# A change to a kernel

A Trainium2 kernel in Tile. Each change is traced through the code before it is run; then its result is given, and at the end why.

## The kernel

This version passes the check below. Lines that stand in the diff are not repeated here, as marked.

~~~python
# ... lines 1 to 3 stand in the diff
from concourse import mybir
from concourse.masks import make_identity
# ... lines 6 to 11 stand in the diff
PSUM = bass.MemoryType.PSUM
DRAM = bass.MemoryType.DRAM
P = 128
C = 256
KC = C // P
H = 4
D = C // H
E = 6
# ... lines 20 to 27 stand in the diff
def gnn_ffn_kernel(ctx: ExitStack, tc: tile.TileContext, a: dict, out: bass.AP):
    nc = tc.nc
    x, adj = a["x"], a["adj"]
    N = x.shape[0]
# ... lines 32 to 53 stand in the diff
        st = pool.tile([P, G, 6], F32, name="ln_st")
        mv = pool.tile([P, G, 2], F32, name="ln_mv")
        for r in range(G):
            nc.vector.bn_stats(st[:, r, :], src[:, r, :])
            nc.vector.bn_aggr(mv[:, r, :], st[:, r, :])
        rstd = pool.tile([P, G], F32, name="ln_rstd")
        nc.gpsimd.tensor_scalar(rstd, mv[:, :, 1], EPS, None, op0=OP.add)
        nc.gpsimd.tensor_tensor(rstd, rstd, mhalf, OP.pow)
        nmr = pool.tile([P, G], F32, name="ln_nmr")
        nc.vector.scalar_tensor_tensor(nmr, mv[:, :, 0], -1.0, rstd, op0=OP.mult, op1=OP.mult)
        for r in range(G):
            nc.gpsimd.tensor_scalar(
                dst[:, r, :], src[:, r, :], rstd[:, r : r + 1], nmr[:, r : r + 1], op0=OP.mult, op1=OP.add
            )
    def transposed(psum, src, name="tp"):
        ps = psum.tile([P, KC, GR], F32, name=name)
        for k in range(KC):
# ... lines 71 to 209 stand in the diff
        bias = one.tile([P, C], F32, name="bias")
        with tc.tile_pool(name="f_prep", bufs=1) as prep, tc.tile_pool(name="f_pps", bufs=1, space=PSUM) as pps:
            ln = prep.tile([2 * KC, P], F32, name="ln")
            nc.sync.dma_start(ln[:KC], a["L0_ffn_ln_w"].rearrange("(k p) -> k p", p=P))
            nc.sync.dma_start(ln[KC:], a["L0_ffn_ln_b"].rearrange("(k p) -> k p", p=P))
            wr = prep.tile([P, KC, C], F32, name="wr")
            nc.sync.dma_start(wr, a["L0_ffn_W"].rearrange("(k p) c -> p k c", p=P))
            nc.scalar.dma_start(bias, bcast_rows(a["L0_ffn_b"]))
            ps = pps.tile([P, 2 * KC], F32, name="ps_ln")
            nc.tensor.transpose(ps, ln, ident[: 2 * KC, : 2 * KC])
            lnT = prep.tile([P, 2 * KC], F32, name="lnT")
            nc.vector.tensor_copy(lnT, ps)
            lbb = prep.tile([P, KC, P], F32, name="lbb")
            nc.vector.tensor_copy(lbb, lnT[:, KC:, None].to_broadcast([P, KC, P]))
            ps = pps.tile([P, KC, C], F32, name="ps_w")
            for k in range(KC):
                for o in range(KC):
                    nc.tensor.transpose(ps[:, k, o * P : (o + 1) * P], wr[:, o, k * P : (k + 1) * P], ident)
            raw = prep.tile([P, KC, C], F32, name="raw")
            nc.vector.tensor_copy(raw, ps)
            ps = pps.tile([P, C], F32, name="ps_b")
            for k in range(KC):
                nc.vector.tensor_scalar(wT[:, k, :], raw[:, k, :], lnT[:, k : k + 1], None, op0=OP.mult)
                nc.tensor.matmul(ps, lbb[:, k, :], raw[:, k, :], start=(k == 0), stop=(k == KC - 1))
            nc.vector.tensor_tensor(bias, ps, bias, OP.add)
        work = scope.enter_context(tc.tile_pool(name="f_work", bufs=6))
        small = scope.enter_context(tc.tile_pool(name="f_small", bufs=8))
        ps_t = scope.enter_context(tc.tile_pool(name="f_pst", bufs=2, space=PSUM))
# ... lines 238 to 244 stand in the diff
                th = work.tile([P, G, C], F32, name="th")
                nc.scalar.activation(th, yg, AF.Tanh)
                nc.vector.scalar_tensor_tensor(th, th, 0.01, yg, op0=OP.mult, op1=OP.add)
                z = work.tile([P, G, C], F32, name="z")
                nc.scalar.activation(z, th, AF.Silu)
                n = work.tile([P, G, C], F32, name="n")
                normalise(small, n, z)
                pt = transposed(ps_t, n)
                nT = work.tile([P, KC, GR], F32, name="nT")
                nc.scalar.copy(nT, pt)
                po = ps_o.tile([P, G, C], F32, name="po")
                for r in range(G):
                    for k in range(KC):
                        nc.tensor.matmul(
                            po[:, r, :],
                            nT[:, k, r * P : (r + 1) * P],
                            wT[:, k, :],
                            start=(k == 0),
                            stop=(k == KC - 1),
                        )
# ... lines 265 to 279 stand in the diff
        rw1 = one.tile([P, KC, RH], F32, name="rw1")
        nc.sync.dma_start(rw1, a["L1_ffn_router_w1"].rearrange("(k p) f -> p k f", p=P))
        rw2 = one.tile([RH, E], F32, name="rw2")
        nc.sync.dma_start(rw2, a["L1_ffn_router_w2"])
        rb2 = one.tile([P, E], F32, name="rb2")
        nc.sync.dma_start(rb2, bcast_rows(a["L1_ffn_router_b2"]))
        ew = []
        for i in range(3):
            t = one.tile([P, E, KC, C], F32, name=f"ew{i}")
            src = a[f"L1_ffn_expert_w{i + 1}"]
            for e in range(E):
                nc.scalar.dma_start(t[:, e], src[e].rearrange("(k p) f -> p k f", p=P))
            ew.append(t)
        b3 = one.tile([E, C], F32, name="b3")
        nc.sync.dma_start(b3, a["L1_ffn_expert_b3"])
        NB = 1 + 2 * E * KC
        br = one.tile([NB, P], F32, name="br")
        nc.sync.dma_start(br[:1], a["L1_ffn_router_b1"][None, :])
        for i in range(2):
            at = 1 + i * E * KC
            nc.sync.dma_start(
                br[at : at + E * KC], a[f"L1_ffn_expert_b{i + 1}"].rearrange("e (k p) -> (e k) p", p=P)
            )
        bT = one.tile([P, NB], F32, name="bT")
        fT = one.tile([P, KC, N], F32, name="fT")
        wts = one.tile([P, NT, E], F32, name="wts")
        wtsT = one.tile([E, N], F32, name="wtsT")
        with tc.tile_pool(name="r_work", bufs=3) as work, tc.tile_pool(name="r_one", bufs=1) as rone, tc.tile_pool(
            name="r_ps", bufs=2, space=PSUM
        ) as psum:
            ps = psum.tile([P, GR], F32, name="ps_r")
            nc.tensor.transpose(ps[:, :NB], br, ident[:NB, :NB])
# ... lines 312 to 319 stand in the diff
                    nc.tensor.matmul(
                        ps[:RH], rw1[:, k, :], fT[:, k, g * GR : (g + 1) * GR], start=(k == 0), stop=(k == KC - 1)
                    )
                rh = work.tile([RH, GR], F32, name="rh")
                nc.scalar.activation(rh, ps[:RH], AF.Relu, bias=bT[:RH, 0:1])
                ps = psum.tile([P, G, E], F32, name="ps_l")
                for r in range(G):
                    nc.tensor.matmul(ps[:, r, :], rh[:, r * P : (r + 1) * P], rw2, start=True, stop=True)
                nc.vector.tensor_tensor(
                    lg[:, g * G : (g + 1) * G, :], ps, rb2[:, None, :].to_broadcast([P, G, E]), OP.add
                )
            def over(t):
                return t[:, :, None].to_broadcast([P, NT, E])
            def best(src, name):
                t = rone.tile([P, NT], F32, name=name)
                nc.vector.tensor_reduce(t, src, axis=AX.X, op=OP.max)
                return t
            nc.vector.tensor_tensor(lg, lg, over(best(lg, "lmax")), OP.subtract)
            nc.scalar.activation(lg, lg, AF.Exp)
            tot = rone.tile([P, NT], F32, name="tot")
            nc.vector.tensor_reduce(tot, lg, axis=AX.X, op=OP.add)
            nc.vector.reciprocal(tot, tot)
            nc.vector.tensor_tensor(lg, lg, over(tot), OP.mult)
            order = rone.tile([P, NT, E], F32, name="order")
            for e in range(E):
                nc.gpsimd.memset(order[:, :, e : e + 1], float(E - e))
            hot, tops = [], []
            for i in range(2):
                tops.append(best(lg, f"top{i}"))
                oh = rone.tile([P, NT, E], F32, name=f"hot{i}")
                nc.vector.tensor_tensor(oh, lg, over(tops[i]), OP.is_equal)
                nc.vector.tensor_tensor(oh, oh, order, OP.mult)
                nc.vector.tensor_tensor(oh, oh, over(best(oh, f"at{i}")), OP.is_equal)
                hot.append(oh)
                if i == 0:
                    nc.vector.scalar_tensor_tensor(lg, oh, -4.0, lg, op0=OP.mult, op1=OP.add)
            w2 = rone.tile([P, NT], F32, name="w2")
            nc.vector.tensor_tensor(w2, tops[1], tops[0], OP.subtract)
            nc.scalar.activation(w2, w2, AF.Exp)
            w1 = rone.tile([P, NT], F32, name="w1")
            nc.vector.tensor_scalar(w1, w2, 1.0, None, op0=OP.add)
            nc.vector.reciprocal(w1, w1)
            nc.vector.tensor_tensor(w2, w2, w1, OP.mult)
            nc.vector.tensor_tensor(wts, hot[0], over(w1), OP.mult)
            nc.vector.tensor_tensor(hot[1], hot[1], over(w2), OP.mult)
            nc.vector.tensor_tensor(wts, wts, hot[1], OP.add)
            for g in range(NG):
                ps = psum.tile([P, GR], F32, name="ps_r")
                for r in range(G):
                    nc.tensor.transpose(ps[:E, r * P : (r + 1) * P], wts[:, g * G + r, :], ident)
                nc.vector.tensor_copy(wtsT[:, g * GR : (g + 1) * GR], ps[:E])
        work = scope.enter_context(tc.tile_pool(name="m_work", bufs=3))
        ps_h = scope.enter_context(tc.tile_pool(name="m_psh", bufs=2, space=PSUM))
        ps_o = scope.enter_context(tc.tile_pool(name="m_pso", bufs=2, space=PSUM))
        for g in range(NG):
            cols = slice(g * GR, (g + 1) * GR)
            acc = work.tile([P, G, C], F32, name="acc")
            po = ps_o.tile([P, G, C], F32, name="po")
# ... lines 378 to 384 stand in the diff
                    ph = ps_h.tile([P, KC, GR], F32, name="ph")
                    for o in range(KC):
                        for k in range(KC):
                            nc.tensor.matmul(
                                ph[:, o, :],
                                ew[i][:, e, k, o * P : (o + 1) * P],
                                src[:, k, :],
                                start=(k == 0),
                                stop=(k == KC - 1),
                            )
                    src = work.tile([P, KC, GR], F32, name=f"h{i}")
                    for o in range(KC):
                        b = 1 + (i * E + e) * KC + o
                        if i == 0:
                            nc.scalar.activation(src[:, o, :], ph[:, o, :], AF.Relu, bias=bT[:, b : b + 1])
                        else:
                            nc.vector.tensor_scalar(
                                src[:, o, :], ph[:, o, :], bT[:, b : b + 1], 0.0, op0=OP.add, op1=OP.max
                            )
                po = ps_o.tile([P, G, C], F32, name="po")
                for r in range(G):
                    for k in range(KC):
                        nc.tensor.matmul(
                            po[:, r, :],
                            src[:, k, r * P : (r + 1) * P],
                            ew[2][:, e, k, :],
                            start=(k == 0),
                            stop=(k == KC - 1),
                        )
                for r in range(G):
                    t = g * G + r
                    nc.vector.scalar_tensor_tensor(
                        acc[:, r, :], po[:, r, :], wts[:, t, e : e + 1], acc[:, r, :], op0=OP.mult, op1=OP.add
                    )
            nc.sync.dma_start(rows_of(out, g), acc)
_INS = [
    "x", "adj", "L0_gnn_W", "L0_gnn_a1", "L0_gnn_a2", "L0_ffn_ln_w", "L0_ffn_ln_b", "L0_ffn_W", "L0_ffn_b",
    "L1_gnn_W1", "L1_gnn_a1", "L1_gnn_W2", "L1_gnn_a2",
    "L1_ffn_router_w1", "L1_ffn_router_b1", "L1_ffn_router_w2", "L1_ffn_router_b2",
    "L1_ffn_expert_w1", "L1_ffn_expert_b1", "L1_ffn_expert_w2", "L1_ffn_expert_b2",
    "L1_ffn_expert_w3", "L1_ffn_expert_b3",
]
def kernel(**inputs):
    import numpy as _np
    import concourse.bacc as _bacc
    from concourse.bass_utils import run_bass_kernel_spmd as _run
    nc = _bacc.Bacc("TRN2", target_bir_lowering=False, num_devices=1)
    arrays, args = {}, {}
    for name in _INS:
        v = _np.ascontiguousarray(inputs[name])
        arrays[f"in_{name}_dram"] = v
        args[name] = nc.dram_tensor(
            f"in_{name}_dram", v.shape, mybir.dt.from_np(v.dtype), kind="ExternalInput"
        ).ap()
    out = nc.dram_tensor("out_0_dram", arrays["in_x_dram"].shape, F32, kind="ExternalOutput").ap()
    with tile.TileContext(nc) as tc:
        gnn_ffn_kernel(tc, args, out)
    r = _run(nc, [arrays], core_ids=[0])
    return r.results[0]["out_0_dram"]
~~~

## The check

Each version is built for the chip and then run in the instruction-level simulator with its race detector on. The run must end, and the outputs must be finite and agree with the reference within bounds. A version can fail by a data race, a semaphore race, a deadlock, NaN or inf, wrong values, a read of memory that it has not written, or a refusal by the build. The simulator fills memory that was never written with NaN and refuses most reads of bytes that still belong to an earlier tile. Tile gives a tile its slot at its first write; tiles of one tag take their slots in the order in which the code first writes them, while other ready work may be reordered; a deadlock over slots is found when the kernel is built.

## Change 1, to the kernel above

~~~diff
--- before.py
+++ after.py
@@ -1,3 +1,4 @@
+import math
 from contextlib import ExitStack
 import concourse.bass as bass
 import concourse.tile as tile
@@ -6,6 +7,7 @@
 from concourse._compat import with_exitstack
 F32 = mybir.dt.float32
 BF16 = mybir.dt.bfloat16
+F16 = mybir.dt.float16
 AF = mybir.ActivationFunctionType
 OP = mybir.AluOpType
 AX = mybir.AxisListType
@@ -20,8 +22,12 @@
 G = 4
 EPS = 1e-5
 LEAK = 0.2
-NEG = -9.0e15
 FFN_STEPS = 30
+DV = D + 1
+BIG = 2.0**60
+SCALE = 16.0
+LOW = 2.0**11
+TINY = 1e-30
 def bcast_rows(ap, n=P):
     return bass.AP(tensor=ap.tensor, offset=ap.offset, ap=[[0, n]] + [list(x) for x in ap.ap])
 @with_exitstack
@@ -32,22 +38,28 @@
     NT = N // P
     NG = NT // G
     GR = G * P
-    CH = min(2048, N // 2)
-    NCH = N // CH
-    SUB = min(1024, CH)
-    FC = 512
+    NJ = NT // 2
     const = ctx.enter_context(tc.tile_pool(name="const", bufs=1))
     keep = ctx.enter_context(tc.tile_pool(name="keep", bufs=1))
     dram = ctx.enter_context(tc.tile_pool(name="dram", bufs=1, space=DRAM))
     ident = const.tile([P, P], F32, name="ident")
     make_identity(nc, ident)
+    ident16 = const.tile([P, P], BF16, name="ident16")
+    nc.gpsimd.tensor_copy(ident16, ident)
+    mone = const.tile([P, 1], F32, name="mone")
+    nc.gpsimd.memset(mone, -1.0)
+    ones8 = const.tile([2 * H, P], F32, name="ones8")
+    nc.gpsimd.memset(ones8, 1.0)
+    lnscale = const.tile([P, 1], F32, name="lnscale")
+    nc.gpsimd.memset(lnscale, math.log(SCALE))
     mhalf = const.tile([P, G], F32, name="mhalf")
     nc.gpsimd.memset(mhalf, -0.5)
-    feat = keep.tile([P, NT * C], F32, name="feat")
-    xT = feat.rearrange("p (k n) -> p k n", k=KC)
-    xr = feat.rearrange("p (t c) -> p t c", c=C)
-    edges = dram.tile([N, N], BF16, name="edges")
+    edges = dram.tile([NT, P, N], BF16, name="edges")
+    fd = dram.tile([2 * H, N], F32, name="fd")
+    x1d = dram.tile([N, C], F32, name="x1d")
     x2d = dram.tile([N, C], F32, name="x2d")
+    h1d = dram.tile([N, C], F32, name="h1d")
+    x3d = dram.tile([N, C], F32, name="x3d")
     def rows_of(t, g):
         return t[g * GR : (g + 1) * GR, :].rearrange("(r p) c -> p r c", p=P)
     def normalise(pool, dst, src):
@@ -71,139 +83,336 @@
             for r in range(G):
                 nc.tensor.transpose(ps[:, k, r * P : (r + 1) * P], src[:, r, k * P : (k + 1) * P], ident)
         return ps
-    def attention(tag, W, a_src, a_dst, first, finish):
+    def turned(q):
+        return q % 2 == 1
+    def attention(tag, src, norm, W, a_src, a_dst, chunks, first, finish):
+        starts = [sum(chunks[:c]) for c in range(len(chunks))]
+        CM = max(chunks)
         with ExitStack() as scope:
             lay = scope.enter_context(tc.tile_pool(name=f"{tag}_lay", bufs=1))
-            hh = lay.tile([P, NT, C], F32, name="hh")
-            f1 = lay.tile([P, NT, H], F32, name="f1")
-            f2 = lay.tile([P, H, N], F32, name="f2")
-            with tc.tile_pool(name=f"{tag}_prep", bufs=1) as prep, tc.tile_pool(
-                name=f"{tag}_pps", bufs=3, space=PSUM
-            ) as pps:
-                w = prep.tile([P, KC, C + H], F32, name="w")
+            vals = lay.tile([P, NT, H, 2, 2, DV], F16, name="vals")
+            r = lay.tile([P, NT, H], F32, name="r")
+            f2b = lay.tile([P, NT, H], F32, name="f2b")
+            hs = lay.tile([P, 1, H, DV], F32, name="hs")
+            mask = scope.enter_context(tc.tile_pool(name=f"{tag}_mask", bufs=4))
+            made = scope.enter_context(tc.tile_pool(name=f"{tag}_made", bufs=2))
+            masks, arow, stage = {}, {}, {}
+            def load_mask(c, g):
+                n0, w = starts[c] * P, chunks[c] * P
+                m = masks[c, g] = mask.tile([P, 8, CM * P], BF16, name="m")
+                nc.sync.dma_start(
+                    m[:, :, :w], edges[g * 8 : (g + 1) * 8, :, n0 : n0 + w].rearrange("j p n -> p j n")
+                )
+            def load_rows(c, j):
+                nt = chunks[c]
+                arow[c, j] = made.tile([P, CM, 2 * P], BF16, name="ar", bufs=3)
+                nc.gpsimd.dma_start(
+                    arow[c, j][:, :nt, :],
+                    adj[starts[c] * P : (starts[c] + nt) * P, j * P : (j + 2) * P].rearrange("(t p) n -> p t n", p=P),
+                )
+            def turn(pool, c, j):
+                nt = chunks[c]
+                tp = pool.tile([P, CM * P], BF16, name="tp_m")
+                for t in range(nt):
+                    nc.tensor.transpose(
+                        tp[:, t * P : (t + 1) * P], arow[c, j - j % 2][:, t, (j % 2) * P : (j % 2 + 1) * P], ident16
+                    )
+                return tp
+            def to_mask(dst, tp, c, j):
+                w = chunks[c] * P
+                nc.vector.tensor_scalar(
+                    dst[:, :w], tp[:, :w], 0.0, -1.0 if turned(j // 2) else 1.0, op0=OP.is_gt, op1=OP.mult
+                )
+            def first_masks(pool, j):
+                g = j // 8
+                if j % 8 == 0:
+                    masks[0, g] = mask.tile([P, 8, CM * P], BF16, name="m")
+                for jj in (j, j + 1):
+                    to_mask(masks[0, g][:, jj % 8, :], turn(pool, 0, jj), 0, jj)
+                if j % 8 == 6:
+                    w = chunks[0] * P
+                    nc.sync.dma_start(
+                        edges[g * 8 : (g + 1) * 8, :, :w].rearrange("j p n -> p j n"), masks[0, g][:, :, :w]
+                    )
+            with ExitStack() as ps:
+                prep = ps.enter_context(tc.tile_pool(name=f"{tag}_prep", bufs=1))
+                work = ps.enter_context(tc.tile_pool(name=f"{tag}_pw", bufs=2))
+                ps_t = ps.enter_context(tc.tile_pool(name=f"{tag}_ppt", bufs=1, space=PSUM))
+                ps_f = ps.enter_context(tc.tile_pool(name=f"{tag}_ppf", bufs=1, space=PSUM))
+                ps_h = ps.enter_context(tc.tile_pool(name=f"{tag}_pph", bufs=1, space=PSUM))
+                ps_m = ps.enter_context(tc.tile_pool(name=f"{tag}_ppm", bufs=1, space=PSUM))
+                if first:
+                    for j in range(0, 6, 2):
+                        load_rows(0, j)
+                else:
+                    load_mask(0, 0)
+                w = prep.tile([P, KC, C + 2 * H], F32, name="w")
                 for k in range(KC):
-                    nc.sync.dma_start(
+                    nc.scalar.dma_start(
                         w[:, k, :C].rearrange("p (h o) -> p h o", h=H),
                         W[:, k * P : (k + 1) * P, :].rearrange("h p o -> p h o"),
                     )
                 ab = prep.tile([P, 2, H, D], F32, name="ab")
                 nc.scalar.dma_start(ab[:, 0], bcast_rows(a_src))
                 nc.scalar.dma_start(ab[:, 1], bcast_rows(a_dst))
-                wa = prep.tile([P, KC, H], F32, name="wa")
-                wab = prep.tile([P, KC, H, P], F32, name="wab")
                 prod = prep.tile([P, 2, H, D], F32, name="prod")
                 for k in range(KC):
                     wk = w[:, k, :C].rearrange("p (h o) -> p h o", h=H)
                     for s in range(2):
                         nc.vector.tensor_tensor(prod[:, s], wk, ab[:, s], OP.mult)
-                    nc.vector.tensor_reduce(w[:, k, C:], prod[:, 0], axis=AX.X, op=OP.add)
-                    nc.vector.tensor_reduce(wa[:, k, :], prod[:, 1], axis=AX.X, op=OP.add)
-                    nc.vector.tensor_copy(wab[:, k], wa[:, k, :, None].to_broadcast([P, H, P]))
-                for t in range(NT):
-                    ps = pps.tile([P, C + H], F32, name="ps_h")
+                    nc.vector.tensor_reduce(
+                        w[:, k, C:].rearrange("p (s h) -> p s h", s=2), prod, axis=AX.X, op=OP.add
+                    )
+                xT = prep.tile([P, KC, N], F32, name="xT")
+                xs = prep.tile([P, KC, NG], F32, name="xs")
+                f8 = ps_f.tile([P, NT, 2 * H], F32, name="f8")
+                for g in range(NG):
+                    t = work.tile([P, G, C], F32, name="t", bufs=3)
+                    nc.sync.dma_start(t, rows_of(src, g))
+                    if norm:
+                        n = work.tile([P, G, C], F32, name="n", tag="nv")
+                        normalise(work, n, t)
+                    else:
+                        n = t
+                    pt = transposed(ps_t, n)
                     for k in range(KC):
-                        nc.tensor.matmul(
-                            ps, xT[:, k, t * P : (t + 1) * P], w[:, k, :], start=(k == 0), stop=(k == KC - 1)
+                        nc.scalar.activation(
+                            xT[:, k, g * GR : (g + 1) * GR],
+                            pt[:, k, :],
+                            AF.Identity,
+                            bias=0.0 if norm else mone,
+                            accum_out=xs[:, k, g : g + 1],
                         )
-                    nc.scalar.copy(hh[:, t, :], ps[:, :C])
-                    nc.vector.tensor_copy(f1[:, t, :], ps[:, C:])
-                for h in range(H):
-                    for c in range(N // FC):
-                        ps = pps.tile([P, FC], F32, name="ps_f")
+                    for tt in range(g * G, (g + 1) * G):
                         for k in range(KC):
                             nc.tensor.matmul(
-                                ps, wab[:, k, h, :], xT[:, k, c * FC : (c + 1) * FC], start=(k == 0), stop=(k == KC - 1)
+                                f8[:, tt, :],
+                                xT[:, k, tt * P : (tt + 1) * P],
+                                w[:, k, C:],
+                                start=(k == 0),
+                                stop=(k == KC - 1),
                             )
-                        dst = f2[:, h, c * FC : (c + 1) * FC]
-                        if c % 2:
-                            nc.scalar.copy(dst, ps)
+                    if first:
+                        first_masks(ps_m, 2 * g)
+                        load_rows(0, 2 * g + 6)
+                    elif g % 2 == 1:
+                        load_mask(0, g // 2) if g > 1 else None
+                fs = prep.tile([P, NT, 2 * H], F32, name="fs")
+                nc.scalar.copy(fs, f8)
+                for k in range(2):
+                    pt = ps_t.tile([P, KC, GR], F32, name="tp")
+                    nc.tensor.transpose(
+                        pt[:, 0, :P], fs[:, k * NT // 2 : (k + 1) * NT // 2, :].rearrange("p t s -> p (t s)"), ident
+                    )
+                    rt = work.tile([P, P], F32, name="rt")
+                    nc.scalar.copy(rt, pt[:, 0, :P])
+                    nc.sync.dma_start(
+                        fd[:, k * N // 2 : (k + 1) * N // 2].rearrange("s (t p) -> t s p", p=P), rt
+                    )
+                fm = prep.tile([P, 2 * H], F32, name="fm")
+                nc.vector.tensor_reduce(fm, f8.rearrange("p t s -> p s t"), axis=AX.X, op=OP.max)
+                pt = ps_t.tile([P, KC, GR], F32, name="tp")
+                nc.tensor.transpose(pt[: 2 * H, 0, :P], fm, ident)
+                fx = prep.tile([2 * H, 1], F32, name="fx")
+                nc.vector.tensor_reduce(fx, pt[: 2 * H, 0, :P], axis=AX.X, op=OP.max)
+                dm = prep.tile([2 * H, 2 * H], F32, name="dm")
+                nc.vector.tensor_scalar(dm, ident[: 2 * H, : 2 * H], fx, None, op0=OP.mult)
+                pt = ps_t.tile([P, KC, GR], F32, name="tp")
+                nc.tensor.matmul(pt[:, 0, : 2 * H], ones8, dm, start=True, stop=True)
+                mb = prep.tile([P, 1, H], F32, name="mb")
+                nc.vector.tensor_copy(mb[:, 0, :], pt[:, 0, H : 2 * H])
+                bd = prep.tile([P, 2, NT, H], F32, name="bd")
+                gm = prep.tile([P, NT, H], F32, name="gm")
+                nc.vector.tensor_tensor(gm, fs[:, :, H:], mb.to_broadcast([P, NT, H]), OP.subtract)
+                nc.scalar.activation(bd[:, 0], gm, AF.Exp, bias=lnscale)
+                nc.scalar.activation(bd[:, 1], gm, AF.Exp, bias=lnscale, scale=LEAK)
+                for q in range(NJ):
+                    if turned(q):
+                        nc.gpsimd.tensor_scalar(
+                            bd[:, 1, 2 * q : 2 * q + 2, :], bd[:, 1, 2 * q : 2 * q + 2, :], -1.0, None, op0=OP.mult
+                        )
+                nc.vector.tensor_tensor(r, fs[:, :, :H], mb.to_broadcast([P, NT, H]), OP.add)
+                nc.scalar.activation(r, r, AF.Exp, scale=1.0 - LEAK)
+                nc.gpsimd.tensor_scalar(f2b, fs[:, :, H:], BIG, None, op0=OP.mult)
+                xt = prep.tile([P, KC], F32, name="xt")
+                nc.vector.tensor_reduce(xt, xs, axis=AX.X, op=OP.add)
+                xsb = prep.tile([P, KC, P], F32, name="xsb")
+                nc.gpsimd.tensor_copy(xsb, xt[:, :, None].to_broadcast([P, KC, P]))
+                for g in range(NG):
+                    ph = ps_h.tile([P, G, 512], F32, name="ph")
+                    for i in range(G):
+                        t = g * G + i
+                        for k in range(KC):
+                            nc.tensor.matmul(
+                                ph[:, i, :C],
+                                xT[:, k, t * P : (t + 1) * P],
+                                w[:, k, :C],
+                                start=(k == 0),
+                                stop=(k == KC - 1),
+                            )
+                    for part in range(2):
+                        b = bd[:, part, g * G : (g + 1) * G, :, None]
+                        v = work.tile([P, G, H, DV], F32, name="v", tag="nv")
+                        nc.vector.tensor_tensor(
+                            v[:, :, :, :D],
+                            ph[:, :, :C].rearrange("p i (h o) -> p i h o", h=H),
+                            b.to_broadcast([P, G, H, D]),
+                            OP.mult,
+                        )
+                        nc.gpsimd.tensor_copy(v[:, :, :, D : D + 1], b)
+                        hi = vals[:, g * G : (g + 1) * G, :, part, 0, :]
+                        nc.scalar.copy(hi, v)
+                        nc.vector.tensor_tensor(v, v, hi, OP.subtract)
+                        nc.scalar.activation(vals[:, g * G : (g + 1) * G, :, part, 1, :], v, AF.Copy, scale=LOW)
+                    if first:
+                        first_masks(ps_m, 2 * (g + NG))
+                        if 2 * (g + NG) + 6 < NT:
+                            load_rows(0, 2 * (g + NG) + 6)
+                pt = ps_t.tile([P, KC, GR], F32, name="tp")
+                for k in range(KC):
+                    nc.tensor.matmul(pt[:, 0, :C], xsb[:, k, :], w[:, k, :C], start=(k == 0), stop=(k == KC - 1))
+                nc.scalar.activation(
+                    hs[:, 0, :, :D], pt[:, 0, :C].rearrange("p (h o) -> p h o", h=H), AF.Copy, scale=TINY
+                )
+                nc.gpsimd.memset(hs[:, 0, :, D : D + 1], TINY * N)
+            fpool = scope.enter_context(tc.tile_pool(name=f"{tag}_f", bufs=2))
+            work = scope.enter_context(tc.tile_pool(name=f"{tag}_work", bufs=2))
+            ps_o = scope.enter_context(tc.tile_pool(name=f"{tag}_pso", bufs=1, space=PSUM))
+            ps_m = scope.enter_context(tc.tile_pool(name=f"{tag}_psm", bufs=1, space=PSUM)) if first else None
+            units = [(c, h, q) for c in range(len(chunks)) for h in range(H) for q in range(NJ)]
+            f1b, steps, accs = {}, {}, {}
+            def load_f1(c, h):
+                n0, w = starts[c] * P, chunks[c] * P
+                f1b[c, h] = fpool.tile([P, CM * P], F32, name="f1b")
+                nc.sync.dma_start(f1b[c, h][:, :w], bcast_rows(fd[h, n0 : n0 + w]))
+            def step_of(c, h, q):
+                w = chunks[c] * P
+                st = steps[c, h, q] = work.tile([P, 2, CM * P], BF16, name="st", bufs=3)
+                for s in range(2):
+                    nc.scalar.activation(
+                        st[:, s, :w], f1b[c, h][:, :w], AF.Relu, bias=f2b[:, 2 * q + s, h : h + 1], scale=BIG
+                    )
+            def sums(c, h):
+                nt = chunks[c]
+                u = work.tile([P, CM, 2, DV], F32, name="u", bufs=1)
+                for i0, acc in accs.pop((c, h)):
+                    n = min(nt - i0, acc.shape[1])
+                    both = acc[:, :n, : 4 * DV].rearrange("p i (b s c) -> p i b s c", b=2, s=2)
+                    lo = work.tile([P, 4, 2, DV], F32, name="lo")
+                    nc.scalar.activation(lo[:, :n], both[:, :, :, 1, :], AF.Copy, scale=1.0 / LOW)
+                    nc.vector.tensor_tensor(u[:, i0 : i0 + n], both[:, :, :, 0, :], lo[:, :n], OP.add)
+                return u
+            def close(c, h, u):
+                nt, t0 = chunks[c], starts[c]
+                v = work.tile([P, CM, DV], F32, name="v", bufs=1)
+                nc.vector.tensor_tensor(
+                    v[:, :nt], u[:, :nt, 0, :], r[:, t0 : t0 + nt, h : h + 1].to_broadcast([P, nt, DV]), OP.mult
+                )
+                nc.vector.tensor_tensor(v[:, :nt], v[:, :nt], u[:, :nt, 1, :], OP.add)
+                yield
+                nc.vector.tensor_tensor(v[:, :nt], v[:, :nt], hs[:, :, h, :].to_broadcast([P, nt, DV]), OP.add)
+                z = work.tile([P, CM, 1], F32, name="z")
+                nc.vector.reciprocal(z[:, :nt], v[:, :nt, D : D + 1])
+                o = work.tile([P, CM, D], F32, name="o", bufs=1)
+                nc.vector.tensor_tensor(o[:, :nt], v[:, :nt, :D], z[:, :nt].to_broadcast([P, nt, D]), OP.mult)
+                e = work.tile([P, CM, D], F32, name="e", bufs=1)
+                nc.scalar.activation(e[:, :nt], o[:, :nt], AF.Exp)
+                yield
+                finish(t0, nt, h, o[:, :nt], e[:, :nt], work)
+            todo = []
+            def make(c):
+                n0, w = starts[c] * P, chunks[c] * P
+                load_rows(c, 0)
+                load_rows(c, 2)
+                for j in range(NT):
+                    if j % 2 == 0:
+                        st = made.tile([P, 2, CM * P], BF16, name="ms")
+                        if j + 4 < NT:
+                            load_rows(c, j + 4)
+                    tp = turn(ps_m, c, j)
+                    yield
+                    to_mask(st[:, j % 2, :], tp, c, j)
+                    if j % 2 == 1:
+                        nc.sync.dma_start(
+                            edges[j - 1 : j + 1, :, n0 : n0 + w].rearrange("j p n -> p j n"), st[:, :, :w]
+                        )
+                    if j < NT - 4:
+                        yield
+            load_f1(0, 0)
+            step_of(*units[0])
+            closing, making = None, None
+            for at, (c, h, q) in enumerate(units):
+                nt, w = chunks[c], chunks[c] * P
+                if q == 0 and h == 0 and first and c + 1 < len(chunks):
+                    making = make(c + 1)
+                if q == 4 and at + NJ < len(units):
+                    load_f1(*units[at + NJ - 4][:2])
+                if at + 1 < len(units):
+                    step_of(*units[at + 1])
+                m = masks[c, q // 4][:, 2 * (q % 4) : 2 * (q % 4) + 2, :w]
+                st = steps.pop((c, h, q))
+                m1 = work.tile([P, 2, CM * P], BF16, name="m1", bufs=3)
+                nc.vector.tensor_tensor(
+                    m1[:, :, :w], st[:, :, :w], m, OP.logical_and if turned(q) else OP.min
+                )
+                if not turned(q):
+                    m2 = work.tile([P, 2, CM * P], BF16, name="m2")
+                    nc.vector.tensor_tensor(m2[:, :, :w], m, m1[:, :, :w], OP.subtract)
+                if making is not None:
+                    next(making, None)
+                if q == 0:
+                    if at:
+                        pc, ph_ = units[at - 1][:2]
+                        closing = close(pc, ph_, sums(pc, ph_))
+                    half = [4, nt - 4] if nt > 6 else [nt // 2, nt - nt // 2]
+                    accs[c, h] = [
+                        (0, ps_o.tile([P, 4, 512], F32, name="acc0")),
+                        (half[0], ps_o.tile([P, CM - 4, 512], F32, name="acc1")),
+                    ]
+                    where = [(accs[c, h][i][1], k) for i in range(2) for k in range(half[i])]
+                elif q in (2, 4, 6) and closing is not None:
+                    next(closing, None)
+                for s in range(2):
+                    j = 2 * q + s
+                    v = vals[:, j, h].rearrange("p b s c -> p (b s c)")
+                    for i in range(nt):
+                        acc, k = where[i]
+                        rows = slice(i * P, (i + 1) * P)
+                        if turned(q):
+                            ops = [(m1, slice(0, 4 * DV)), (m, slice(2 * DV, 4 * DV))]
                         else:
-                            nc.vector.tensor_copy(dst, ps)
-            mask = scope.enter_context(tc.tile_pool(name=f"{tag}_mask", bufs=2))
-            score = scope.enter_context(tc.tile_pool(name=f"{tag}_score", bufs=5))
-            work = scope.enter_context(tc.tile_pool(name=f"{tag}_work", bufs=2))
-            small = scope.enter_context(tc.tile_pool(name=f"{tag}_small", bufs=4))
-            ps_t = scope.enter_context(tc.tile_pool(name=f"{tag}_pst", bufs=3, space=PSUM))
-            ps_o = scope.enter_context(tc.tile_pool(name=f"{tag}_pso", bufs=2, space=PSUM))
-            ready = []
-            for it in range(NT):
-                rows = slice(it * P, (it + 1) * P)
-                m = mask.tile([P, N], BF16, name="m")
-                if first:
-                    nc.gpsimd.dma_start(m, adj[rows, :])
-                    nc.vector.tensor_scalar(m, m, 0.0, NEG, op0=OP.is_le, op1=OP.mult)
-                    nc.sync.dma_start(edges[rows, :], m)
-                else:
-                    nc.sync.dma_start(m, edges[rows, :])
-                po = ps_o.tile([P, H, D], F32, name="po")
-                den = small.tile([P, NCH, H], F32, name="den")
-                for h in range(H):
-                    if h == 1 and ready:
-                        finish(*ready.pop(), work, ps_t)
-                    top = small.tile([P, NCH], F32, name="top")
-                    ss = []
-                    for c in range(NCH):
-                        cols = slice(c * CH, (c + 1) * CH)
-                        s = score.tile([P, CH], F32, name="s")
-                        nc.gpsimd.tensor_tensor(s, m[:, cols], f2[:, h, cols], OP.add)
-                        nc.vector.tensor_scalar(
-                            s, s, f1[:, it, h : h + 1], None, op0=OP.add, op1=OP.max, accum_out=top[:, c : c + 1]
-                        )
-                        nc.vector.scalar_tensor_tensor(s, s, LEAK, s, op0=OP.mult, op1=OP.max)
-                        ss.append(s)
-                    neg = small.tile([P, 1], F32, name="neg")
-                    nc.vector.tensor_scalar(neg, top[:, 0:1], top[:, 1:2], -1.0, op0=OP.max, op1=OP.mult)
-                    ntop = small.tile([P, 1], F32, name="ntop")
-                    nc.vector.scalar_tensor_tensor(ntop, neg, LEAK, neg, op0=OP.mult, op1=OP.min)
-                    for c, s in enumerate(ss):
-                        nc.scalar.activation(s, s, AF.Exp, bias=ntop, scale=1.0, accum_out=den[:, c, h : h + 1])
-                        for q in range(CH // SUB):
-                            pt = ps_t.tile([P, SUB], F32, name="pt")
-                            for b in range(SUB // P):
-                                at = q * SUB + b * P
-                                nc.tensor.transpose(pt[:, b * P : (b + 1) * P], s[:, at : at + P], ident)
-                            wT = work.tile([P, SUB], F32, name="wT", bufs=2)
-                            nc.scalar.copy(wT, pt)
-                            for b in range(SUB // P):
-                                j = (c * CH + q * SUB) // P + b
-                                nc.tensor.matmul(
-                                    po[:, h, :],
-                                    wT[:, b * P : (b + 1) * P],
-                                    hh[:, j, h * D : (h + 1) * D],
-                                    start=(j == 0),
-                                    stop=(j == NT - 1),
-                                )
-                dsum = small.tile([P, H], F32, name="dsum")
-                nc.vector.tensor_tensor(dsum, den[:, 0, :], den[:, 1, :], OP.add)
-                nc.vector.reciprocal(dsum, dsum)
-                v = work.tile([P, H, D], F32, name="v")
-                nc.vector.tensor_tensor(v, po, dsum[:, :, None].to_broadcast([P, H, D]), OP.mult)
-                e = work.tile([P, H, D], F32, name="e")
-                nc.vector.tensor_scalar(e, v, 0.0, None, op0=OP.min)
-                nc.scalar.activation(e, e, AF.Exp)
-                nc.vector.tensor_scalar(e, e, -1.0, None, op0=OP.add)
-                nc.vector.scalar_tensor_tensor(v, v, 0.0, e, op0=OP.max, op1=OP.add)
-                ready.append((it, v.rearrange("p h d -> p (h d)")))
-            finish(*ready.pop(), work, ps_t)
-    def add_rows(src):
-        def finish(it, u, work, ps_t):
-            old = work.tile([P, C], F32, name="old")
-            nc.scalar.dma_start(old, src[it * P : (it + 1) * P, :])
-            nc.vector.tensor_tensor(xr[:, it, :], u, old, OP.add)
+                            ops = [(m1, slice(0, 2 * DV)), (m2, slice(2 * DV, 4 * DV))]
+                        for n, (lhs, cols) in enumerate(ops):
+                            nc.tensor.matmul(
+                                acc[:, k, cols],
+                                lhs[:, s, rows],
+                                v[:, cols],
+                                start=(j == 0 and n == 0),
+                                stop=(j == NT - 1 and n == 1),
+                                skip_group_check=True,
+                            )
+                if h == H - 1 and q % 4 == 3 and c + 1 < len(chunks):
+                    load_mask(c + 1, q // 4)
+            closing = close(c, h, sums(c, h))
+            for _ in closing:
+                pass
+    def to_rows(dst, src=None):
+        def finish(t, n, h, u, e, work):
+            def block(x):
+                return x[t * P : (t + n) * P, h * D : (h + 1) * D].rearrange("(r p) d -> p r d", p=P)
+            if src is None:
+                nc.vector.tensor_scalar(u, u, 0.0, None, op0=OP.max)
+            else:
+                old = work.tile([P, 8, D], F32, name="old", bufs=1)
+                nc.sync.dma_start(old[:, :n], block(src))
+                nc.vector.scalar_tensor_tensor(u, u, 0.0, old[:, :n], op0=OP.max, op1=OP.add)
+            res = work.tile([P, 8, D], F32, name="res", bufs=1)
+            nc.vector.scalar_tensor_tensor(res[:, :n], e, 1.0, u, op0=OP.min, op1=OP.add)
+            nc.sync.dma_start(block(dst), res[:, :n])
         return finish
-    def to_columns(it, u, work, ps_t):
-        pt = ps_t.tile([P, SUB], F32, name="pt")
-        for k in range(KC):
-            nc.tensor.transpose(pt[:, k * P : (k + 1) * P], u[:, k * P : (k + 1) * P], ident)
-        nc.vector.tensor_copy(xT[:, :, it * P : (it + 1) * P], pt[:, :C].rearrange("p (k i) -> p k i", k=KC))
-    with tc.tile_pool(name="in", bufs=3) as pool, tc.tile_pool(name="in_ps", bufs=2, space=PSUM) as psum:
-        for g in range(NG):
-            t = pool.tile([P, G, C], F32, name="t")
-            nc.sync.dma_start(t, rows_of(x, g))
-            n = pool.tile([P, G, C], F32, name="n")
-            normalise(pool, n, t)
-            nc.scalar.copy(xT[:, :, g * GR : (g + 1) * GR], transposed(psum, n))
-    attention("g0", a["L0_gnn_W"], a["L0_gnn_a1"], a["L0_gnn_a2"], True, add_rows(x))
+    attention(
+        "g0", x, True, a["L0_gnn_W"], a["L0_gnn_a1"], a["L0_gnn_a2"], [7, 7, 6, 6, 6], True, to_rows(x1d, x)
+    )
     with ExitStack() as scope:
         one = scope.enter_context(tc.tile_pool(name="f_one", bufs=1))
         wT = one.tile([P, KC, C], F32, name="wT")
@@ -238,7 +447,9 @@
         ps_o = scope.enter_context(tc.tile_pool(name="f_pso", bufs=2, space=PSUM))
         y = one.tile([P, NT, C], F32, name="y")
         for g in range(NG):
-            normalise(small, y[:, g * G : (g + 1) * G, :], xr[:, g * G : (g + 1) * G, :])
+            t = work.tile([P, G, C], F32, name="t")
+            nc.sync.dma_start(t, rows_of(x1d, g))
+            normalise(small, y[:, g * G : (g + 1) * G, :], t)
         for _ in range(FFN_STEPS):
             for g in range(NG):
                 yg = y[:, g * G : (g + 1) * G, :]
@@ -265,15 +476,23 @@
                 nc.vector.tensor_tensor(yg, po, bias[:, None, :].to_broadcast([P, G, C]), OP.add)
         for g in range(NG):
             yg = y[:, g * G : (g + 1) * G, :]
-            nc.vector.tensor_tensor(yg, yg, xr[:, g * G : (g + 1) * G, :], OP.add)
+            t = work.tile([P, G, C], F32, name="t")
+            nc.sync.dma_start(t, rows_of(x1d, g))
+            nc.vector.scalar_tensor_tensor(yg, yg, -1.0, t, op0=OP.add, op1=OP.add)
             nc.sync.dma_start(rows_of(x2d, g), yg)
-        for g in range(NG):
-            n = work.tile([P, G, C], F32, name="n")
-            normalise(small, n, y[:, g * G : (g + 1) * G, :])
-            nc.scalar.copy(xT[:, :, g * GR : (g + 1) * GR], transposed(ps_t, n))
     for n, name in enumerate(("L1_gnn_W1", "L1_gnn_W2")):
         av = a[f"L1_gnn_a{n + 1}"]
-        attention(f"g{n + 1}", a[name], av[:, :D], av[:, D:], False, add_rows(x2d) if n else to_columns)
+        attention(
+            f"g{n + 1}",
+            h1d if n else x2d,
+            not n,
+            a[name],
+            av[:, :D],
+            av[:, D:],
+            [8, 8, 8, 8],
+            False,
+            to_rows(x3d, x2d) if n else to_rows(h1d),
+        )
     with ExitStack() as scope:
         one = scope.enter_context(tc.tile_pool(name="m_one", bufs=1))
         RH = a["L1_ffn_router_w1"].shape[1]
@@ -312,8 +531,10 @@
             nc.vector.tensor_copy(bT, ps[:, :NB])
             lg = rone.tile([P, NT, E], F32, name="lg")
             for g in range(NG):
+                t = work.tile([P, G, C], F32, name="t")
+                nc.sync.dma_start(t, rows_of(x3d, g))
                 n = work.tile([P, G, C], F32, name="n")
-                normalise(work, n, xr[:, g * G : (g + 1) * G, :])
+                normalise(work, n, t)
                 nc.scalar.copy(fT[:, :, g * GR : (g + 1) * GR], transposed(psum, n))
                 ps = psum.tile([P, GR], F32, name="ps_r")
                 for k in range(KC):
@@ -378,7 +599,9 @@
             for r in range(G):
                 at = g * GR + r * P
                 nc.tensor.matmul(po[:, r, :], wtsT[:, at : at + P], b3, start=True, stop=True)
-            nc.vector.tensor_tensor(acc, po, xr[:, g * G : (g + 1) * G, :], OP.add)
+            t = work.tile([P, G, C], F32, name="t")
+            nc.sync.dma_start(t, rows_of(x3d, g))
+            nc.vector.scalar_tensor_tensor(acc, po, -1.0, t, op0=OP.add, op1=OP.add)
             for e in range(E):
                 src = fT[:, :, cols]
                 for i in range(2):
~~~

### Trace

1. Hunks in order.
- Imports and constants: `F16`, `DV = 65`, `BIG`, `SCALE`, `LOW`, `TINY`; `NEG` removed.
- Setup: `ident16`, `mone`, `ones8`, `lnscale`; `feat` removed; DRAM tiles `edges` [NT,P,N], `fd` [8,N], `x1d`, `h1d`, `x3d`.
- `attention` rewritten: `vals`, `r`, `f2b`, `hs`, pools `mask`, `made`; PSUM `tp`, `f8`, `ph`, `tp_m`, `acc0`, `acc1`; generators `make`, `close`.
- `to_rows` stores per-head blocks.
- FFN and MoE hunks load `x1d`, `x3d` in place of `xr`, with a `-1.0` where they are added back; the layer 1 hunk passes `x2d` and `h1d` as sources.

2. Sizes. The chunks [7,7,6,6,6] and [8,8,8,8] both sum to 32, so NT = 32, N = 4096, NG = 8, NJ = 16, GR = 512, KC = 2.

3. PSUM. Prep: `tp` 4096 B = 2 banks, `f8` 1024 B = 1, `ph` 4×512×4 = 8192 B = 4, `tp_m` 1792 B = 1: total 8, fits. Main loop, g0: `acc0` 4, `acc1` CM−4 = 3, `tp_m` 1: 8. Layer 1: 4 + 4, `ps_m` is None: 8. Each `acc[:, k]` is one bank. `half` is [4,3], [3,3] or [4,4], inside the slots.

4. SBUF in g0 prep, per partition. `vals` 32×4×4×65×2 = 66560; `r`, `f2b`, `hs` 2064; `mask` 4×14336 = 57344; `ar` 3×3584 = 10752; `ms` 2×3584 = 7168; const about 1500; subtotal 145388. `prep`: `w` 2112, `ab` 2048, `prod` 2048, `xT` 32768, `fs`, `bd`, `xsb` 1024 each, `gm` 512, small about 250: 42810. `work`: `t` 12288, tag `nv` 2×4160 = 8320, `rt` 1024, norm tiles about 500: 22132. Total about 210300 against about 212992 usable. Layer 1 prep: `mask` 65536, no `ar` or `ms`, total about 200600. Layer 1 main: 68624 + 65536 + 1500, `f1b` 8192, `st` 12288, `m1` 12288, `m2` 8192, `u` 4160, `lo` 4160, `v` 2080, `o`, `e`, `old`, `res` 8192: about 195300. g0 main, with `ar` and `ms`, is near 198000. All fit; g0 prep has about 2.6 KiB to spare before padding.

5. Does `ar` (3 slots) cycle? Prep loads j = 0, 2, 4; `first_masks(ps_m, 0)` reads j = 0, 1, then `load_rows(0, 6)` takes the freed slot. The second loop ends with g = 4 loading j = 30; g = 5 gives 32, refused by `< NT`. In `make`, `load_rows(c, j + 4)` at j = 0 is the third live tile; at j = 2 the tile of 0 has been read by both turns. No cycle.

6. Does `make` finish in time? Yields: 32 + 28 = 60 over 64 units. Call 1 turns j = 0; j = 27 is masked on call 56, which stops at its second yield; call 57 turns 28; calls 58, 59, 60, 61 mask 28, 29, 30, 31. Call n runs at unit n−1. `load_mask(c + 1, q // 4)` runs at the end of units 51, 55, 59, 63. Unit 51 is call 52, which masks j = 25, and g = 0 needs j ≤ 7. Unit 55 needs j ≤ 15, unit 59 j ≤ 23, unit 63 j ≤ 31, stored on call 61. Every `edges` read follows its store in code order.

7. Mask slots, 4 bufs. `masks[c + 1, g]` is written after q = 4g+3 of h = 3, the last reader of `masks[c, g]`. For layer 1 prep: `load_mask(0, 0)`, then g = 3, 5, 7 load 1, 2, 3; g = 1 is skipped. All four exist. Layer 0 writes `edges` columns for all five chunks and all j, so the [8,8,8,8] reads meet written bytes.

8. Accumulation flags. At j = 0, n = 0 (q = 0, not turned) `start` writes columns 0:130. The Trainium skill, page "PSUM — Partial Sum Buffer", says the first matmul clears the bits of the whole bank, so n = 1 on 130:260 overwrites. Later matmuls add. Turned: m = −1, `m1` = and(st, m) = 1 where st > 0, the `bd[:, 1]` sign is flipped, so the sum is m1·(−v₂) + (−1)(−v₂) = (1 − m1)·v₂, the unturned (m − m1)·v₂ in effect. The algebra agrees with the unturned branch. `sums` reads the old accumulators before the new `ps_o.tile` is written; `close` is advanced at q = 2, 4, 6, three calls for two yields, reaching `finish`.

9. `load_f1(*units[at + NJ - 4][:2])` at q = 4 indexes at+12, the next head's q = 0; the guard fails only in the last block (at + 16 ≥ len). `step_of(units[at + 1])` at q = 15 finds the tile loaded.

10. The store to `fd`. `fs[:, half]` is [128, 16×8 = 128]; transposed, partition index = t×8 + s, free = p. `rt` is [128,128]. The destination is `fd[:, ...].rearrange("s (t p) -> t s p")`, shape [16,8,128]. The element order agrees: (t, s, p). The two shapes differ in rank, [16,8,128] against [128,128], with equal counts. Does the DMA accept unequal shapes? The Trainium skill, page "DMA: Bandwidth & Descriptors", mentions DMAs whose two sides split their dims differently; it does not say what the builder asserts. No finding follows.

11. Is the step exact? `st` = Relu(BIG·f1 + BIG·f2) in bf16; `min` with m = 1 gives 1 once f1 + f2 > 2^-60. Magnitudes near 2^60×100 are finite in bf16. `r` = exp(0.8(f1 + max f2)) stays finite below an argument of 88. Weights: r·exp(f2 − M) = exp(f1 + f2)·exp(−0.2(f1 + M)), and exp(0.2(f2 − M)) carries the same factor. Consistent. `hi` ≤ 16·|h| and the residual times 2048 fit fp16 for |h| far below 4096.

12. The `+1` offset. `finish` stores max(o,0) + min(exp o, 1) = elu + 1. `x1d`: normalisation ignores the shift, `-1.0` removes it, so `x2d` is exact. `h1d`: `bias=mone` with `norm` false. `x3d`: `-1.0` in the MoE line. exp(o) overflows only past 88.

13. Operand legality. `tp_m` is a bf16 transpose output, even length, aligned. The accumulation matmuls pair a bf16 `lhs` with an fp16 `v`; the Trainium skill does not say whether mixed 2-byte operands are allowed. `nc.vector.tensor_tensor(v, v, hi, ...)` has both inputs at partition 0. GpSimd's compute touches only SBUF, `b`, `fs` and `xt` among others. The `adj` cast load is on the GpSimd queue, as casts require. `f8` shares one bank across tt with sequential groups, k = 0 then k = 1, each closed before the next start. In `sums`, ScalarE and VectorE read one PSUM tile, and the vector add waits on `lo`. `finish` writes `u` (that is `o`) after Exp has read it, a tracked dependency.

14. Name reuse. In prep `w` is the weight tile; nested helpers bind `w` locally; the main loop rebinds it after the last weight use. `r` is not rebound in `attention`. `hs` is written in both column ranges before `close`. `u[:, i0 : i0 + n]` for nt = 6 uses n = 4 for `acc0` (min(6, 4)) although `half[0]` = 3, so `acc0[:, 3]` is read: that bank was never written under this tile. `where` covers k = 0..2 only. Chunks 2, 3, 4 of g0 have nt = 6. The values go to `u[:, 3]` and are then overwritten by `acc1`, but the read itself touches bytes that belong to the earlier `acc0` tile from chunk 1.

15. Weighing. Step 14 holds on every schedule: at the first `sums` of chunk 2, h = 0, `lo[:, :4]` reads `acc0` bank 3, still owned by an earlier tile, and the simulator refuses such a read. Ahead of it stand only possible build refusals (steps 4, 10, 13), which the printed lines do not establish. The forecast is a stale-tile read.

Verdict before the run: it reads memory that it has not written, or goes out of bounds (chance of passing: 10 in 100).

### Result

The version read memory that it had not written, or went out of bounds.

~~~text
RuntimeError: Attempt to read data for psum tensor acc0_6288 (id: 136) accessed memory that's potentially conflicting with
  - acc0_5629 (line 369, id: 126)
~~~

## Trying a fix

Step 14 found it. In the message, `acc0_6288` is the tile being read, likely chunk 2's first; `acc0_5629`, from line 369, is likely chunk 1's last, still owning bank 3. `sums` must take each count from `half`, as `where` does, so the tuple carries it.

~~~diff
--- before.py
+++ after.py
@@ -296,6 +296,5 @@
                 nt = chunks[c]
                 u = work.tile([P, CM, 2, DV], F32, name="u", bufs=1)
-                for i0, acc in accs.pop((c, h)):
-                    n = min(nt - i0, acc.shape[1])
+                for i0, n, acc in accs.pop((c, h)):
                     both = acc[:, :n, : 4 * DV].rearrange("p i (b s c) -> p i b s c", b=2, s=2)
                     lo = work.tile([P, 4, 2, DV], F32, name="lo")
@@ -367,8 +366,8 @@
                     half = [4, nt - 4] if nt > 6 else [nt // 2, nt - nt // 2]
                     accs[c, h] = [
-                        (0, ps_o.tile([P, 4, 512], F32, name="acc0")),
-                        (half[0], ps_o.tile([P, CM - 4, 512], F32, name="acc1")),
+                        (0, half[0], ps_o.tile([P, 4, 512], F32, name="acc0")),
+                        (half[0], half[1], ps_o.tile([P, CM - 4, 512], F32, name="acc1")),
                     ]
-                    where = [(accs[c, h][i][1], k) for i in range(2) for k in range(half[i])]
+                    where = [(accs[c, h][i][2], k) for i in range(2) for k in range(half[i])]
                 elif q in (2, 4, 6) and closing is not None:
                     next(closing, None)
~~~

For 6 row tiles `sums` now reads banks 0 to 2 of each accumulator, exactly those the matmuls wrote, and fills `u` at 0:3 and 3:6. Chunks of 7 and 8 keep 4+3 and 4+4. No tile or slot is added. What remains is a hidden fault in chunks 2 to 4, the two later attention layers, or the final values, none of which the first run completed; the bounds make a pass likely. Chance of passing: 85 in 100.

The patched version gave wrong values.

~~~text
output 0 (4096, 256): relative error 5.035e-01 (under 2e-2 is asked for); farthest at (2190, 177): -1.3195487260818481 for 2.5343666076660156
~~~

### A second try, on top of the first

The first fault is gone: the run ended, and wrong values that it hid now show, 5.035e-01 against 2e-2. In `to_mask`, a non-edge of a turned pair gives `is_gt` 0.0, and 0.0 times -1.0 is -0.0. The Trainium skill, page "DVE: scalar operands, raw-bit mode, write accounting and state across instructions", says that logical ops count -0.0 as true. So `OP.logical_and` of a positive `st` and -0.0 gives 1, and `m1` admits non-edges in half of the pairs; step 8 weighed only m = -1. The unturned `min` gives 0 there. The mask needs a positive zero: (adj <= 0) - 1 gives -1 on an edge and +0.0 elsewhere. Mending it in `to_mask` serves `first_masks`, `make` and every later read of `edges`.

~~~diff
--- before.py
+++ after.py
@@ -122,5 +122,10 @@
                 w = chunks[c] * P
                 nc.vector.tensor_scalar(
-                    dst[:, :w], tp[:, :w], 0.0, -1.0 if turned(j // 2) else 1.0, op0=OP.is_gt, op1=OP.mult
+                    dst[:, :w],
+                    tp[:, :w],
+                    0.0,
+                    1.0,
+                    op0=OP.is_le if turned(j // 2) else OP.is_gt,
+                    op1=OP.subtract if turned(j // 2) else OP.mult,
                 )
             def first_masks(pool, j):
~~~

Turned masks become exactly -1 on an edge and 1 - 1 = +0.0 elsewhere, so `logical_and` yields 0 for every non-edge, and the sign algebra of step 8 holds. Unturned masks are unchanged, and no tile, space or instruction is added. The remaining risk is that the wrong values have another source, such as the split sums or the fallback row `hs`; recounting their algebra shows no disagreement. Chance of passing: 85 in 100.

The patched version passed the check.

The run confirms both patches on the simulator: the first ended the refused read, and the second, changing only `to_mask`, brought the values within bounds. It does not show which chunk each named tile belonged to, and the patched version was not run on a chip. The patches cure both faults, the first for the check. No overlap and no part of the change is given up.

## Why change 1 failed

The check's rule decides the first failure: the simulator refuses most reads of bytes that still belong to an earlier tile, this one among them. Chunks 0 and 1 were protected because for `nt` = 7 and 8 the count in `sums` equals `half`.

By the code this read would not harm a chip (not run): the row copied into `u[:, 3]` is rewritten by the `acc1` pass before `close`, and no matmul targets that bank in a 6-tile chunk.

The second failure rests on another rule: a logical op judges the bit pattern, so the sign of a zero counts. The kernel before the change added its mask to the scores and used no logical op.

On a chip. Only the checker objects to this; by the code and the pages no harm to the result on a chip follows (not run).

The trace in hindsight. Step 14 decided the first run, by the real cause.

Step 8 is false in "The algebra agrees with the unturned branch": it tested edges only, and the second run's wrong values went away once non-edges of turned pairs became +0.0.

The numbers of steps 3 to 7 and 9 recount correctly. Reaching the simulator settles the build doubts of steps 4, 10 and 13, for the build only. Step 2 took N = 4096 from the chunk sums; the shape of `x` is not printed, but the second run's message gives the output as (4096, 256), which bears it out.

To carry over. Where a tile sized for the largest chunk is filled by one count (`half`) and drained by another (`min(nt - i0, acc.shape[1])`), evaluate both for every distinct chunk size, the smallest included, and compare the rows read with the rows written. Where a computed value, such as a mask, feeds a logical op, evaluate it where it should be zero as well (here the non-edges), down to the sign of the zero.
